# A change to a kernel

A Trainium2 kernel in Tile for eight cores. Each change is traced through the code before it is run; then its result is given, and at the end why.

## The inputs

From the reference program:

~~~python
kernel_name = 'mk_conv_attn_hybrid_d2_conv_nchw256_52d0c3'
~~~

The reference program's inputs, by name, type and shape, before any split over the cores:

~~~text
x: bfloat16 [1, 256, 48, 48]
L0_conv_Wq: bfloat16 [256, 256]
L0_conv_bq: bfloat16 [256]
L0_conv_Wk: bfloat16 [256, 256]
L0_conv_bk: bfloat16 [256]
L0_conv_Wv: bfloat16 [256, 256]
L0_conv_bv: bfloat16 [256]
L0_conv_Wo: bfloat16 [256, 256]
L0_conv_bo: bfloat16 [256]
L1_attn_W0: bfloat16 [256, 256]
L1_attn_b0: bfloat16 [256]
L1_attn_Ws: bfloat16 [256, 64]
L1_attn_bs: bfloat16 [64]
L1_attn_Wqkv: bfloat16 [256, 768]
L1_attn_bqkv: bfloat16 [768]
L1_attn_Wout: bfloat16 [256, 256]
L1_attn_bout: bfloat16 [256]
L1_ffn_Wg: bfloat16 [256, 8]
L1_ffn_bg: bfloat16 [8]
L1_ffn_W1: bfloat16 [8, 256, 1024]
L1_ffn_b1: bfloat16 [8, 1024]
L1_ffn_W2: bfloat16 [8, 1024, 256]
L1_ffn_b2: bfloat16 [8, 256]
~~~

## The kernel

This version passes the check below. Lines that stand in the diff are not repeated here, as marked.

~~~python
import concourse.bass as bass
import concourse.tile as tile
from concourse import mybir
from concourse.masks import make_identity
ACT = mybir.ActivationFunctionType
ALU = mybir.AluOpType
AX = mybir.AxisListType
F32 = mybir.dt.float32
BF = mybir.dt.bfloat16
I32 = mybir.dt.int32
U32 = mybir.dt.uint32
PSUM = bass.MemoryType.PSUM
GROUPS = [list(range(8))]
NPX = 2304
# ... lines 15 to 24 stand in the diff
    nc = tc.nc
    X = ins["x"].rearrange("a c h w -> (a c) (h w)")
    OUT = outs[0].rearrange("a c h w -> (a c) (h w)")
# ... lines 28 to 34 stand in the diff
        nc.vector.memset(dum[:], 0.0)
        nc.scalar.activation(dum[:, 1:2], dum[:, 0:1], ACT.Exp)
        rows_e = cp.tile([6, 128], BF, name="rows_e")
        nc.scalar.dma_start(out=rows_e[0:2, :], in_=w["L0_conv_bk"].rearrange("(a n) -> a n", n=128))
        nc.scalar.dma_start(out=rows_e[2:6, :].rearrange("p (d n) -> p d n", d=2), in_=w["L0_conv_bq"].rearrange("(a b n) -> a b n", b=1, n=64).broadcast_to([4, 2, 64]))
        bvb = cp.tile([128, 256], BF, name="bvb")
        nc.scalar.dma_start(out=bvb[:], in_=vec("L0_conv_bv").broadcast_to([128, 256]))
        nhalf = cp.tile([128, 3, 1], F32, name="nhalf")
        nc.vector.memset(nhalf[:], -0.5)
# ... lines 44 to 49 stand in the diff
        nc.gpsimd.memset(gm[:], 0.125)
        nc.gpsimd.affine_select(out=gm[:], in_=gm[:], compare_op=ALU.is_ge, fill=0.0, base=0, pattern=[[-8, 16], [0, 8]], channel_multiplier=1)
        nc.gpsimd.affine_select(out=gm[:], in_=gm[:], compare_op=ALU.is_ge, fill=0.0, base=7, pattern=[[8, 16], [0, 8]], channel_multiplier=-1)
        def load2(name, n, eng):
            t = cp.tile([128, 2, n], BF, name="ld_" + name)
            eng.dma_start(out=t[:], in_=w[name].rearrange("(k p) n -> p k n", p=128))
            return t
        wk_n = load2("L0_conv_Wk", 256, nc.gpsimd)
        wq_n = load2("L0_conv_Wq", 256, nc.gpsimd)
        wv_n = load2("L0_conv_Wv", 256, nc.gpsimd)
        n_act = sum(c[2] for c in XCH)
        gmb = cp.tile([128, 128], F32, name="gmb")
        nc.gpsimd.tensor_scalar_mul(gmb[:], gm[:].rearrange("p a b -> p (a b)"), (NPX - n_act) / NPX)
# ... lines 63 to 74 stand in the diff
        wqkv_n = load2("L1_attn_Wqkv", 768, nc.sync)
        wout_n = load2("L1_attn_Wout", 256, nc.sync)
        wg_n = load2("L1_ffn_Wg", 8, nc.sync)
        rows = cp.tile([66, 128], BF, name="rows")
        nc.sync.dma_start(out=rows[0:64, :], in_=w["L1_ffn_b1"].rearrange("e (a n) -> (e a) n", n=128))
        nc.sync.dma_start(out=rows[64:66, :], in_=w["L1_attn_b0"].rearrange("(a n) -> a n", n=128))
        def loadrow(name, n):
            t = cp.tile([1, n], BF, name="row_" + name)
            nc.sync.dma_start(out=t[:], in_=vec(name))
            return t
        bo_r = loadrow("L0_conv_bo", 256)
        bout_r = loadrow("L1_attn_bout", 256)
        bs_r = loadrow("L1_attn_bs", 64)
        bqkv_r = loadrow("L1_attn_bqkv", 768)
        bg_r = loadrow("L1_ffn_bg", 8)
        b2n = cp.tile([8, 256], BF, name="b2n")
# ... lines 91 to 99 stand in the diff
        b0st = wk.tile([128, nblk, 6], F32, name="b0st")
        b1st = wk.tile([128, len(XCH), 6], F32, name="b1st")
        st = wk.tile([128, 4], F32, name="gst")
        blk = 0
        for c, (off, n, a) in enumerate(XCH):
            nc.scalar.activation(junk[:, 0:a], xs[:, 1, off:off + a], ACT.Copy, accum_out=aacc[:, c, 0:1])
            nc.scalar.activation(junk[:, 0:a], xs[:, 1, off:off + a], ACT.Square, accum_out=aacc[:, c, 1:2])
            m = (n + 511) // 512
            for j in range(m):
                nc.vector.bn_stats(b0st[:, blk, :], xs[:, 0, off + j * (n // m):off + (j + 1) * (n // m)])
                blk += 1
            nc.vector.bn_stats(b1st[:, c, :], xs[:, 1, off + a:off + n])
# ... lines 112 to 121 stand in the diff
        woT = cp.tile([128, 2, 256], BF, name="woT")
        w0T = cp.tile([128, 2, 256], BF, name="w0T")
        cole = cp.tile([128, 6], F32, name="cole")
        cols = cp.tile([128, 64], F32, name="cols")
        b0c = cp.tile([128, 2], BF, name="b0c")
        wsf = cp.tile([128, 2, 64], BF, name="wsf")
        bws = cp.tile([1, 64], BF, name="bws")
        bwsb = cp.tile([TT, 64], F32, name="bwsb")
        wq2 = cp.tile([128, 2, 768], BF, name="wq2")
# ... lines 131 to 206 stand in the diff
                        runs.append([c, u, j, 1])
                for c, u, j, m in runs:
# ... lines 209 to 232 stand in the diff
                    for k in range(2):
                        nc.tensor.matmul(ps[:, c, :], w0T[:, k, c * 128:(c + 1) * 128], ws_n[:, k, :], start=k == 0, stop=k == 1)
                nc.vector.tensor_copy(wsf[:], ps[:])
            def fold_bs():
                ps = pj([1, 64])
                for k in range(2):
                    nc.tensor.matmul(ps[:], b0c[:, k:k + 1], ws_n[:, k, :], start=k == 0, stop=k == 1)
                nc.vector.tensor_tensor(bws[:], ps[:], bs_r[:], ALU.add)
                ps = pj([TT, 64])
                nc.tensor.matmul(ps[:], ones[0:1, 0:TT], bws[:], start=True, stop=True)
                nc.vector.tensor_copy(bwsb[:], ps[:])
            def fold_qkv(c, m):
                ps = pj([128, 384])
                for k in range(2):
                    nc.tensor.matmul(ps[:], w0T[:, k, c * 128:(c + 1) * 128], wqkv_n[:, k, m * 384:(m + 1) * 384], start=k == 0, stop=k == 1)
                nc.vector.tensor_copy(wq2[:, c, m * 384:(m + 1) * 384], ps[:])
            def fold_bq(m):
                ps = pj([1, 384])
                for k in range(2):
                    nc.tensor.matmul(ps[:], b0c[:, k:k + 1], wqkv_n[:, k, m * 384:(m + 1) * 384], start=k == 0, stop=k == 1)
                nc.vector.tensor_tensor(bq2r[:, m * 384:(m + 1) * 384], ps[:], bqkv_r[:, m * 384:(m + 1) * 384], ALU.add)
            def late_cols():
                ps = pj([128, 66], BF)
                nc.tensor.transpose(ps[:], rows[:], idb[:66, :66])
                nc.vector.tensor_copy(cols[:], ps[:, 0:64])
                nc.vector.tensor_copy(b0c[:], ps[:, 64:66])
            def late_const():
                make_identity(nc, idf[:])
                nc.gpsimd.memset(mask4[:], 1.0)
                nc.gpsimd.affine_select(out=mask4[:], in_=mask4[:], compare_op=ALU.is_ge, fill=0.0, base=0, pattern=[[-32, 4], [0, 64]], channel_multiplier=1)
                nc.gpsimd.affine_select(out=mask4[:], in_=mask4[:], compare_op=ALU.is_ge, fill=0.0, base=31, pattern=[[32, 4], [0, 64]], channel_multiplier=-1)
                nc.gpsimd.memset(woutm[:], 0.0)
                for b in range(4):
                    r = slice(b * 32, b * 32 + 32)
                    nc.gpsimd.tensor_copy(woutm[r, :, b, :], wout_n[r, :, :])
                nc.gpsimd.memset(sel[:], 1.0)
                nc.gpsimd.affine_select(out=sel[:], in_=sel[:], compare_op=ALU.is_equal, fill=0.0, base=0, pattern=[[-1, 8], [0, 128]], channel_multiplier=1)
# ... lines 270 to 321 stand in the diff
                r = wk.tile([TT, 3, 1], F32, name=tag + "r")
                for i in range(3):
                    nc.vector.bn_stats(st[:, i, :], ti(i))
                    nc.vector.bn_aggr(mv[:, i, :], st[:, i, :])
                nc.gpsimd.tensor_scalar_add(r[:], mv[:, :, 1:2], 1e-5)
                nc.gpsimd.tensor_tensor(r[:], r[:], nhalf[0:TT], ALU.pow)
                return mv, r
            def transpose_tokens(src, name):
                dst = wk.tile([128, 2, T], BF, name=name)
                for k in range(2):
                    ps = pm([128, T], BF)
                    for i in range(3):
                        nc.tensor.transpose(ps[:, i * TT:(i + 1) * TT], src[:, i, k * 128:(k + 1) * 128], idb[:TT, :TT])
                    copy2(k, dst[:, k, :], ps[:])
                return dst
            mv1, r1 = ln_stats("la")
            x1 = wk.tile([TT, 3, 256], BF, name="x1")
            for i in range(3):
                nc.vector.tensor_scalar(x1[:, i, :], ti(i), mv1[:, i, 0:1], None, ALU.subtract)
            for i in range(3):
                nc.tensor.matmul(ti(i), ones[0:1, 0:TT], bout_r[:], start=False, stop=False, skip_group_check=True)
            x1T = transpose_tokens(x1, "x1T")
            ps = pm([TT, 3, 64])
            for i in range(3):
                for k in range(2):
                    nc.tensor.matmul(ps[:, i, :], x1T[:, k, i * TT:(i + 1) * TT], wsf[:, k, :], start=k == 0, stop=k == 1)
            sl = wk.tile([TT, 3, 64], F32, name="sl")
            for i in range(3):
                nc.vector.scalar_tensor_tensor(sl[:, i, :], ps[:, i, :], r1[:, i, :], bwsb[:], ALU.mult, ALU.add)
            mx = wk.tile([TT, 3, 1], F32, name="mx")
            nc.vector.tensor_reduce(mx[:], sl[:], AX.X, ALU.max, negate=True)
            se = wk.tile([TT, 3, 64], BF, name="se")
            sm = wk.tile([TT, 3, 1], F32, name="sm")
            for i in range(3):
                nc.scalar.activation(se[:, i, :], sl[:, i, :], ACT.Exp, bias=mx[:, i, :], accum_out=sm[:, i, :])
            smr = wk.tile([TT, 3, 1], F32, name="smr")
            nc.vector.reciprocal(sm[:], sm[:])
            nc.vector.tensor_tensor(smr[:], sm[:], r1[:], ALU.mult)
            swr = wk.tile([TT, 3, 64], BF, name="swr")
            nc.vector.tensor_tensor(swr[:], se[:], smr[:].broadcast_to([TT, 3, 64]), ALU.mult)
            sw = wk.tile([TT, 3, 64], BF, name="sw")
            nc.vector.tensor_tensor(sw[:], se[:], sm[:].broadcast_to([TT, 3, 64]), ALU.mult)
            zp = pm([128, 3, 64])
            for c in range(3):
                for i in range(3):
                    if c < 2:
                        nc.tensor.matmul(zp[:, c, :], x1[:, i, c * 128:(c + 1) * 128], swr[:, i, :], start=i == 0, stop=i == 2)
                    else:
                        nc.tensor.matmul(zp[:, c, :], ones[0:TT, :], sw[:, i, :], start=i == 0, stop=i == 2)
            zs = wk.tile([128, 192], BF, name="zs")
            nc.vector.tensor_copy(zs[:], zp[:].rearrange("p a b -> p (a b)"))
            zall = wk.tile([128, 8, 192], BF, name="zall")
            with tc.collective(replica_groups=GROUPS, shared_outs=[zall[:]], sems=1) as cc:
                (recv,) = cc.sems
                inc = cc.remote_dma_broadcast_einops(zall[:], zs[:], remote_sem=recv, repeat="R p f -> S p R f")
                cc.wait_inc(recv, inc, acquire=[zall[:]])
            swT = wk.tile([64, T], BF, name="swT")
            ps = pm([64, T], BF)
            for i in range(3):
                nc.tensor.transpose(ps[:, i * TT:(i + 1) * TT], sw[:, i, :], idb[:TT, :TT])
            nc.scalar.copy(swT[:], ps[:])
            zsum = pm([128, 3, 64])
            for r in range(8):
                nc.tensor.matmul(zsum[:].rearrange("p a b -> p (a b)"), idb[:], zall[:, r, :], start=r == 0, stop=r == 7)
            zb = wk.tile([128, 3, 64], BF, name="zb")
            nc.scalar.copy(zb[:], zsum[:])
            den = wk.tile([128, 64], F32, name="den")
            nc.vector.tensor_scalar_add(den[:], zsum[:, 2, :], 1e-9)
            rden = wk.tile([128, 1, 64], F32, name="rden")
            nc.vector.reciprocal(rden[:, 0, :], den[:])
            mr = wk.tile([128, 4, 64], F32, name="mr")
            nc.vector.tensor_tensor(mr[:], mask4[:], rden[:].broadcast_to([128, 4, 64]), ALU.mult)
            qk = pm([128, 6, 64])
            for n in (2, 3, 0, 1, 4, 5):
                for k in range(2):
                    nc.tensor.matmul(qk[:, n, :], wq2[:, k, n * 128:(n + 1) * 128], zb[:, k, :], start=k == 0, stop=False)
                nc.tensor.matmul(qk[:, n, :], bq2r[:, n * 128:(n + 1) * 128], zb[0:1, 2, :], start=False, stop=True)
            kT2 = wk.tile([128, 2, 64], BF, name="kT2")
            nc.vector.tensor_tensor(kT2[:], qk[:, 2:4, :], rden[:].broadcast_to([128, 2, 64]), ALU.mult)
            qm = wk.tile([128, 2, 4, 64], BF, name="qm")
            for n in range(2):
                nc.vector.tensor_tensor(qm[:, n], qk[:, n:n + 1, :].broadcast_to([128, 4, 64]), mr[:], ALU.mult)
            vT = wk.tile([128, 2, 64], BF, name="vT")
            nc.vector.tensor_tensor(vT[:], qk[:, 4:6, :], rden[:].broadcast_to([128, 2, 64]), ALU.mult)
            sc = pm([128, 4, 64])
            for b in range(4):
                for n in range(2):
                    nc.tensor.matmul(sc[n * 64:(n + 1) * 64, b, :], qm[:, n, b, :], kT2[:, n, :], start=True, stop=True)
            smx = wk.tile([128, 4, 1], F32, name="smx")
            nc.vector.tensor_reduce(smx[:], sc[:], AX.X, ALU.max)
            sd = wk.tile([128, 4, 64], F32, name="sd")
            nc.vector.tensor_tensor(sd[:], sc[:], smx[:].broadcast_to([128, 4, 64]), ALU.subtract)
            nc.scalar.activation(sd[:], sd[:], ACT.Exp, scale=32.0 ** -0.5)
            nc.scalar.activation(dum[:, 1:2], sd[0:1, 0, 0:1], ACT.Gelu)
            sz = wk.tile([128, 4, 1], F32, name="sz")
            nc.vector.tensor_reduce(sz[:], sd[:], AX.X, ALU.add)
            nc.vector.reciprocal(sz[:], sz[:])
            sa = wk.tile([128, 4, 64], BF, name="sa")
            nc.vector.tensor_tensor(sa[:], sd[:], sz[:].broadcast_to([128, 4, 64]), ALU.mult)
            vw = wk.tile([128, 2, 2, 256], BF, name="vw")
            for g in range(2):
                ps = pm([128, 2, 256])
                for n in range(2):
                    for b in range(2):
                        nc.tensor.matmul(ps[b * 64:(b + 1) * 64, n, :], vT[:, n, :], woutm[:, n, 2 * g + b, :], start=True, stop=True)
                nc.scalar.copy(vw[:, g], ps[:])
            aT = wk.tile([128, 2, 128], BF, name="aT")
            ps = pm([128, 2, 128], BF)
            for g in range(2):
                nc.tensor.transpose(ps[:, g, :], sa[:, 2 * g:2 * g + 2, :].rearrange("p a b -> p (a b)"), idb[:])
            nc.vector.tensor_copy(aT[:], ps[:])
            mp = pm([64, 256])
            for g in range(2):
                for n in range(2):
                    nc.tensor.matmul(mp[:], aT[:, g, n * 64:(n + 1) * 64], vw[:, g, n, :], start=g == 0 and n == 0, stop=g == 1 and n == 1)
            ms = wk.tile([64, 256], BF, name="ms")
            nc.vector.tensor_copy(ms[:], mp[:])
            for i in range(3):
                nc.tensor.matmul(ti(i), swT[:, i * TT:(i + 1) * TT], ms[:], start=False, stop=i > 0, skip_group_check=True)
            mv2, r2 = ln_stats("lf")
            t1 = wk.tile([TT, 3, 256], F32, name="t1")
            for i in range(3):
                nc.scalar.copy(t1[:, i, :], ti(i))
            x2 = wk.tile([TT, 3, 256], BF, name="x2")
# ... lines 446 to 452 stand in the diff
            lg = pm([TT, 3, 8])
            for i in range(3):
                for k in range(2):
                    nc.tensor.matmul(lg[:, i, :], x2T[:, k, i * TT:(i + 1) * TT], wg_n[:, k, :], start=k == 0, stop=False)
                nc.tensor.matmul(lg[:, i, :], ones[0:1, 0:TT], bg_r[:], start=False, stop=True)
            lgs = wk.tile([TT, 3, 8], F32, name="lgs")
            nc.vector.tensor_copy(lgs[:], lg[:])
            t8 = wk.tile([TT, 3, 8], F32, name="t8")
            i8 = wk.tile([TT, 3, 8], U32, name="i8")
            for i in range(3):
                nc.vector.max_with_indices(t8[:, i, :], i8[:, i, :], lgs[:, i, :])
            i8f = wk.tile([TT, 3, 2], F32, name="i8f")
            nc.vector.tensor_copy(i8f[:], i8[:, :, 0:2])
            dlt = wk.tile([TT, 3, 1], F32, name="dlt")
            nc.vector.tensor_tensor(dlt[:], t8[:, :, 0:1], t8[:, :, 1:2], ALU.subtract)
            gw = wk.tile([TT, 3, 2], F32, name="gw")
            nc.scalar.activation(dlt[:], dlt[:], ACT.Tanh, scale=0.5)
            nc.vector.tensor_scalar(gw[:, :, 0:1], dlt[:], 0.5, 0.5, ALU.mult, ALU.add)
            nc.vector.tensor_scalar(gw[:, :, 1:2], dlt[:], -0.5, 0.5, ALU.mult, ALU.add)
            wd0 = wk.tile([TT, 3, 8], F32, name="wd0")
            wd = wk.tile([TT, 3, 8], BF, name="wd")
            for i in range(3):
                nc.vector.tensor_scalar(wd0[:, i, :], iot[:], i8f[:, i, 0:1], gw[:, i, 0:1], ALU.is_equal, ALU.mult)
                nc.vector.tensor_scalar(lgs[:, i, :], iot[:], i8f[:, i, 1:2], gw[:, i, 1:2], ALU.is_equal, ALU.mult)
            nc.vector.tensor_tensor(wd[:], wd0[:], lgs[:], ALU.add)
            wdp = pm([8, T], BF)
            for i in range(3):
                nc.tensor.transpose(wdp[:, i * TT:(i + 1) * TT], wd[:, i, :], idb[:TT, :TT])
            wdT = wk.tile([8, T], BF, name="wdT")
            nc.vector.tensor_copy(wdT[:], wdp[:])
            wb = wk.tile([128, 8, T], BF, name="wb")
            for e in range(8):
                ps = pm([128, T])
                nc.tensor.matmul(ps[:], sel[:, e, :], wdT[:], start=True, stop=True)
                nc.vector.tensor_copy(wb[:, e, :], ps[:])
            for c in range(2):
                nc.tensor.matmul(accs[c][:, 0:T], b2n[:, c * 128:(c + 1) * 128], wdT[:], start=False, stop=False, skip_group_check=True)
            def up(m):
                e, t = divmod(m, 8)
                hp = pb.tile([128, T], F32, name="hp", bufs=3)
                for k in range(2):
                    nc.tensor.matmul(hp[:], w1[:, e, k, t * 128:(t + 1) * 128], x2T[:, k, :], start=k == 0, stop=k == 1)
                hs = fp.tile([128, T], BF, name="hs")
                nc.scalar.activation(hs[:], hp[:], ACT.Gelu, bias=cols[:, m:m + 1])
                hw = fp.tile([128, T], BF, name="hw")
                nc.vector.tensor_tensor(hw[:], hs[:], wb[:, e, :], ALU.mult)
                return hw
            def down(m, hw):
                e, t = divmod(m, 8)
                for c in range(2):
                    nc.tensor.matmul(accs[c][:, 0:T], w2[:, e, t, c * 128:(c + 1) * 128], hw[:], start=False, stop=m == 63, skip_group_check=True)
            q = []
            for m in range(64):
                q.append(up(m))
                if m >= 2:
                    down(m - 2, q[m - 2])
            down(62, q[62])
            down(63, q[63])
            fo = wk.tile([128, 2, T], BF, name="fo")
            nc.vector.tensor_copy(fo[:, 0, :], accs[0][:, 0:T])
            nc.scalar.copy(fo[:, 1, :], accs[1][:, 0:T])
            fall = wk.tile([128, 8, 2, T], BF, name="fall")
            with tc.collective(replica_groups=GROUPS, shared_outs=[fall[:]], sems=1) as cc:
                (recv,) = cc.sems
                inc = cc.remote_dma_broadcast_einops(fall[:].rearrange("p r c n -> p r (c n)"), fo[:].rearrange("p c n -> p (c n)"), remote_sem=recv, repeat="R p f -> S p R f")
                cc.wait_inc(recv, inc, acquire=[fall[:]])
            for c in range(2):
                (nc.sync, nc.scalar)[c].dma_start(out=OUT[c * 128:(c + 1) * 128, :].rearrange("p (r n) -> p r n", r=8), in_=fall[:, :, c, :])
~~~

## The check

Each version is built for the chip and then run in the instruction-level simulator with its race detector on. The run must end, and the outputs must be finite and agree with the reference within bounds. A version can fail by a data race, a semaphore race, a deadlock, NaN or inf, wrong values, a read of memory that it has not written, or a refusal by the build. The simulator fills memory that was never written with NaN and refuses most reads of bytes that still belong to an earlier tile. Tile gives a tile its slot at its first write; tiles of one tag take their slots in the order in which the code first writes them, while other ready work may be reordered; a deadlock over slots is found when the kernel is built.

## Change 1, to the kernel above

~~~diff
--- before.py
+++ after.py
@@ -15,10 +15,10 @@
 T = 288
 NQ = 1152
 TT = 96
-PER = 5
-NPOS = 432
-NSLOT = (NPOS + PER - 1) // PER
-XCH = ((0, 768, 480), (768, 640, 416), (1408, 512, 320), (1920, 384, 256))
+QT = 9
+NSLOT = 81
+SH = 256
+XCH = ((0, 448, 288), (448, 704, 448), (1152, 704, 448), (1856, 448, 288))
 def input_shard_spec():
     return {}
 def kernel(tc, ins, outs):
@@ -28,7 +28,7 @@
     w = {k: ins[k][:] for k in ins}
     def vec(name):
         return w[name].rearrange("(a n) -> a n", a=1)
-    with tc.tile_pool(name="const", bufs=1) as cp, tc.tile_pool(name="work", bufs=1) as wk, tc.tile_pool(name="psT", bufs=2, space=PSUM) as pt:
+    with tc.tile_pool(name="const", bufs=1) as cp, tc.tile_pool(name="work", bufs=1) as wk, tc.tile_pool(name="psT", bufs=1, space=PSUM) as pt:
         def pj(shape, dt=F32):
             return pt.tile(shape, dt, name="pj", tag="pj")
         dum = wk.tile([1, 2], F32, name="dum")
@@ -44,6 +44,8 @@
         xs = cp.tile([128, 2, NPX], BF, name="xs")
         for off, n, a in XCH:
             nc.sync.dma_start(out=xs[:, :, off:off + n], in_=X[:, off:off + n].rearrange("(k p) n -> p k n", p=128))
+        wz = cp.tile([128, 512], BF, name="wz")
+        nc.vector.memset(wz[:], 0.0)
         idb = cp.tile([128, 128], BF, name="idb")
         make_identity(nc, idb[:])
         gm = cp.tile([128, 16, 8], F32, name="gm")
@@ -63,12 +65,21 @@
         gmc = cp.tile([128, 128], F32, name="gmc")
         nc.gpsimd.tensor_scalar_mul(gmc[:], gm[:].rearrange("p a b -> p (a b)"), 1.0 / NPX)
         pid = nc.sync.partition_id()
-        xo = cp.tile([128, 2, T], BF, name="xo")
-        nc.sync.dma_start(out=xo[:], in_=X[:, bass.ds(pid * T, T)].rearrange("(k p) n -> p k n", p=128))
+        xc = cp.tile([128, 2, 2 * SH + T], BF, name="xc")
+        nc.sync.dma_start(out=xc[:, :, 0:SH], in_=X[:, bass.ds(pid * SH + SH, SH)].rearrange("(k p) n -> p k n", p=128))
+        nc.sync.dma_start(out=xc[:, :, 2 * SH:2 * SH + T], in_=X[:, bass.ds(pid * T, T)].rearrange("(k p) n -> p k n", p=128))
+        nc.sync.dma_start(out=xc[:, :, SH:2 * SH], in_=X[:, 0:SH].rearrange("(k p) n -> p k n", p=128))
+        xo = xc[:, :, 2 * SH:2 * SH + T]
         ones = cp.tile([128, 128], BF, name="ones")
         nc.gpsimd.memset(ones[:], 1.0)
-        va = cp.tile([128, 72, 65], BF, name="va")
-        nc.gpsimd.memset(va[:, :, 64:65], 1.0)
+        kvo = cp.tile([128, 2, 516], BF, name="kvo")
+        kvs = cp.tile([128, 2, 516], BF, name="kvs")
+        kvg = [cp.tile([128, 8, 516], BF, name="kvg%d" % i) for i in range(2)]
+        def vview(t, i):
+            return t[:, i, 256:516].rearrange("p (h d) -> p h d", h=4)
+        for t in (kvo, kvs):
+            for i in range(2):
+                nc.gpsimd.memset(vview(t, i)[:, :, 64:65], 1.0)
         wo_n = load2("L0_conv_Wo", 256, nc.sync)
         w0_n = load2("L1_attn_W0", 256, nc.sync)
         ws_n = load2("L1_attn_Ws", 64, nc.sync)
@@ -91,9 +102,6 @@
         nc.sync.dma_start(out=b2n[:], in_=w["L1_ffn_b2"])
         w1 = cp.tile([128, 8, 2, 1024], BF, name="w1")
         w2 = cp.tile([128, 8, 8, 256], BF, name="w2")
-        for e in range(8):
-            nc.sync.dma_start(out=w1[:, e], in_=w["L1_ffn_W1"][e].rearrange("(k p) n -> p k n", p=128))
-            nc.sync.dma_start(out=w2[:, e], in_=w["L1_ffn_W2"][e].rearrange("(k p) n -> p k n", p=128))
         junk = wk.tile([128, 512], BF, name="junk")
         aacc = wk.tile([128, len(XCH), 2], F32, name="aacc")
         nblk = sum((n + 511) // 512 for _, n, _ in XCH)
@@ -112,10 +120,9 @@
         for h, b in enumerate((b0st, b1st)):
             nc.vector.bn_aggr(st[:, 2 * h:2 * h + 2], b[:])
             nc.vector.scalar_tensor_tensor(st[:, 2 * h + 1:2 * h + 2], st[:, 2 * h:2 * h + 1], st[:, 2 * h:2 * h + 1], st[:, 2 * h + 1:2 * h + 2], ALU.mult, ALU.add)
-        kt = cp.tile([128, 2, NPX], BF, name="kt")
-        xn = cp.tile([128, 2, NPX], BF, name="xn")
-        xon = cp.tile([128, 2, T], BF, name="xon")
-        qd = cp.tile([128, NQ], BF, name="qd")
+        xn = cp.tile([128, 2, 2 * SH + T], BF, name="xn")
+        qd = cp.tile([128, QT, 4, 32], BF, name="qd")
+        qdf = qd[:].rearrange("p t h n -> p (t h n)")
         wqT = cp.tile([128, 2, 256], BF, name="wqT")
         wkT = cp.tile([128, 2, 256], BF, name="wkT")
         wvT = cp.tile([128, 2, 256], BF, name="wvT")
@@ -131,76 +138,98 @@
         bq2r = cp.tile([1, 768], BF, name="bq2r")
         woutm = cp.tile([128, 2, 4, 256], BF, name="woutm")
         mask4 = cp.tile([128, 4, 64], BF, name="mask4")
-        osb = wk.tile([TT, 3, 4, 64], BF, name="osb")
+        osb = wk.tile([128, QT, 64], BF, name="osb")
         sel = cp.tile([8, 8, 128], BF, name="sel")
         iot = cp.tile([TT, 8], F32, name="iot")
         idf = cp.tile([128, 128], F32, name="idf")
         with tc.tile_pool(name="psA", bufs=2, space=PSUM) as pa, tc.tile_pool(name="pexp", bufs=3) as pe:
-            def transpose_w(dst, src, eng):
-                ps = pj([128, 2, 256], BF)
+            def big(shape=(128, 2, 512), dt=F32):
+                return pa.tile(list(shape), dt, name="s", tag="s")
+            def warm(n, ps):
+                for _ in range(n):
+                    nc.tensor.matmul(ps[:, 0, :], wz[:, 0:128], wz[:], start=True, stop=True)
+            def transpose_w(dst, src, eng, ps):
                 for co in range(2):
                     for ci in range(2):
                         nc.tensor.transpose(ps[:, ci, co * 128:(co + 1) * 128], src[:, co, ci * 128:(ci + 1) * 128], idb[:])
                 eng(dst[:], ps[:])
-            ps = pj([128, 6], BF)
-            nc.tensor.transpose(ps[:], rows_e[:], idb[:6, :6])
-            nc.vector.tensor_copy(cole[:], ps[:])
-            transpose_w(wkT, wk_n, nc.scalar.copy)
-            transpose_w(wqT, wq_n, nc.scalar.copy)
-            gps = pa.tile([128, 4], F32, name="gps", tag="s")
-            nc.tensor.matmul(gps[:, 0:2], gm[:].rearrange("p a b -> p (a b)"), st[:, 0:2], start=True, stop=True)
-            for c in range(len(XCH)):
-                nc.tensor.matmul(gps[:, 2:4], gmc[:], aacc[:, c, :], start=c == 0, stop=False)
-            nc.tensor.matmul(gps[:, 2:4], gmb[:], st[:, 2:4], start=False, stop=True)
+            op = pa.tile([128, 3, 512], F32, name="o", tag="o", bufs=1)
+            warm(13, big())
+            nc.tensor.matmul(op[:, 1, 0:6], rows_e[:], idb[:6, :6], start=True, stop=True)
+            nc.vector.tensor_copy(cole[:], op[:, 1, 0:6])
+            transpose_w(wkT, wk_n, nc.scalar.copy, pj([128, 2, 256], BF))
+            transpose_w(wqT, wq_n, nc.scalar.copy, big([128, 2, 256], BF))
+            gps = op[:, 0, 0:4]
+            for c in range(len(XCH) - 1):
+                nc.tensor.matmul(gps[:, 2:4], gmc[:], aacc[:, c, :], start=c == 0, stop=False, skip_group_check=True)
+            nc.tensor.matmul(gps[:, 0:2], gm[:].rearrange("p a b -> p (a b)"), st[:, 0:2], start=False, stop=True, skip_group_check=True)
+            nc.tensor.matmul(gps[:, 2:4], gmb[:], st[:, 2:4], start=False, stop=False, skip_group_check=True)
+            nc.tensor.matmul(gps[:, 2:4], gmc[:], aacc[:, len(XCH) - 1, :], start=False, stop=True, skip_group_check=True)
             gs = wk.tile([128, 2, 2], F32, name="gs")
-            nc.vector.tensor_copy(gs[:].rearrange("p a b -> p (a b)"), gps[:])
+            nc.vector.tensor_copy(gs[:].rearrange("p a b -> p (a b)"), gps)
             ve = wk.tile([128, 2, 1], F32, name="gve")
             nc.vector.tensor_tensor(ve[:], gs[:, :, 0:1], gs[:, :, 0:1], ALU.mult)
             nc.vector.scalar_tensor_tensor(ve[:], gs[:, :, 1:2], 1e-5, ve[:], ALU.add, ALU.subtract)
             gr = wk.tile([128, 2, 1], F32, name="gr")
             nc.gpsimd.tensor_tensor(gr[:], ve[:], nhalf[:, 0:2, :], ALU.pow)
-            def norm(dst, src, eng):
-                for h in range(2):
-                    eng.tensor_scalar(dst[:, h], src[:, h], gs[:, h, 0:1], gr[:, h, :], ALU.subtract, ALU.mult)
-            def proj_k(j, co):
-                sl = slice(j * 384, (j + 1) * 384)
-                if co == 0:
-                    norm(xn[:, :, sl], xs[:, :, sl], nc.vector)
-                ps = pj([128, 384])
-                for k in range(2):
-                    nc.tensor.matmul(ps[:], wkT[:, k, co * 128:(co + 1) * 128], xn[:, k, sl], start=k == 0, stop=k == 1)
-                nc.vector.tensor_scalar_add(kt[:, co, sl], ps[:], cole[:, co:co + 1])
-            def proj_v(i):
-                ps = pj([128, 256])
-                for k in range(2):
-                    nc.tensor.matmul(ps[:], xn[:, k, i * 128:(i + 1) * 128], wvT[:, k, :], start=k == 0, stop=k == 1)
-                nc.vector.tensor_tensor(va[:, 4 * i:4 * i + 4, 0:64], ps[:].rearrange("p (h d) -> p h d", h=4), bvb[:].rearrange("p (h d) -> p h d", h=4), ALU.add)
-            def queries(h):
-                ps = pj([128, T])
+            transpose_w(wvT, wv_n, nc.scalar.copy, pj([128, 2, 256], BF))
+            warm(6, big())
+            for h in range(2):
+                nc.vector.tensor_scalar(xn[:, h], xc[:, h], gs[:, h, 0:1], gr[:, h, :], ALU.subtract, ALU.mult)
+            def proj_k(ps, off, co):
+                for k in range(2):
+                    nc.tensor.matmul(ps, wkT[:, k, co * 128:(co + 1) * 128], xn[:, k, off:off + SH], start=k == 0, stop=k == 1)
+            def evac_k(dst, ps, co, eng):
+                out, in_ = dst[:, :, co * 128:(co + 1) * 128], ps.rearrange("p (a n) -> p a n", a=2)
+                if eng is nc.scalar:
+                    nc.scalar.activation(out, in_, ACT.Identity, bias=cole[:, co:co + 1])
+                else:
+                    eng.tensor_scalar_add(out, in_, cole[:, co:co + 1])
+            def proj_v(dst, ps, off, i):
+                for k in range(2):
+                    nc.tensor.matmul(ps, xn[:, k, off + i * 128:off + (i + 1) * 128], wvT[:, k, :], start=k == 0, stop=k == 1)
+                nc.vector.tensor_tensor(vview(dst, i)[:, :, 0:64], ps.rearrange("p (h d) -> p h d", h=4), bvb[:].rearrange("p (h d) -> p h d", h=4), ALU.add)
+            sa_, sb_ = big(), big()
+            qps = [op[:, 0, 0:T], op[:, 1, 0:T], op[:, 2, 0:T], pj([128, 512])[:, 0:T]]
+            proj_k(sa_[:, 0, 0:SH], SH, 0)
+            evac_k(kvs, sa_[:, 0, 0:SH], 0, nc.vector)
+            for h in range(4):
                 for k in range(2):
                     for d in range(2):
-                        nc.tensor.matmul(ps[d * 64:(d + 1) * 64, :], wqT[:, k, h * 64:(h + 1) * 64], xon[:, k, :], start=k == 0, stop=k == 1)
-                if h < 2:
-                    nc.scalar.activation(qd[:, h * T:(h + 1) * T], ps[:], ACT.Identity, bias=cole[:, 2 + h:3 + h])
+                        nc.tensor.matmul(qps[h][d * 64:(d + 1) * 64, :], wqT[:, k, h * 64:(h + 1) * 64], xn[:, k, 2 * SH:2 * SH + T], start=k == 0, stop=k == 1)
+                out, in_ = qd[:, :, h, :], qps[h].rearrange("p (t n) -> p t n", n=32)
+                if h % 2 == 0:
+                    nc.scalar.activation(out, in_, ACT.Identity, bias=cole[:, 2 + h:3 + h])
                 else:
-                    nc.vector.tensor_scalar_add(qd[:, h * T:(h + 1) * T], ps[:], cole[:, 2 + h:3 + h])
-            norm(xon[:], xo[:], nc.gpsimd)
-            proj_k(0, 0)
-            for h in range(4):
-                queries(h)
-            transpose_w(wvT, wv_n, nc.vector.tensor_copy)
-            proj_v(0)
-            proj_k(0, 1)
-            proj_v(1)
-            proj_v(2)
-            o = pa.tile([128, 2, 512], F32, name="o", bufs=1)
-            def tiles(n):
-                return range(n * PER, min((n + 1) * PER, NPOS))
+                    nc.vector.tensor_scalar_add(out, in_, cole[:, 2 + h:3 + h])
+            for co in range(2):
+                proj_k(sb_[:, 0, co * SH:(co + 1) * SH], 0, co)
+                evac_k(kvo, sb_[:, 0, co * SH:(co + 1) * SH], co, nc.vector)
+            for i in range(2):
+                proj_v(kvo, sb_[:, 1, i * 256:(i + 1) * 256], 0, i)
+            for i in range(2):
+                proj_v(kvs, pj([128, 512])[:, 0:256], SH, i)
+            proj_k(sa_[:, 1, 0:SH], SH, 1)
+            evac_k(kvs, sa_[:, 1, 0:SH], 1, nc.vector)
+            with tc.collective(replica_groups=GROUPS, shared_outs=[kvg[0][:], kvg[1][:]], sems=2) as cc:
+                incs = [cc.remote_dma_broadcast_einops(kvg[i][:], kvo[:, i, :], remote_sem=cc.sems[i], repeat="R p f -> S p R f") for i in range(2)]
+                for i in range(2):
+                    cc.wait_inc(cc.sems[i], incs[i], acquire=[kvg[i][:]])
+            nc.gpsimd.tensor_copy(w1[:, :, 0, 0:1], kvg[1][:, :, 0:1])
+            nc.gpsimd.tensor_copy(w2[:, :, 0, 0:1], kvg[1][:, :, 0:1])
+            for e in range(8):
+                nc.sync.dma_start(out=w1[:, e], in_=w["L1_ffn_W1"][e].rearrange("(k p) n -> p k n", p=128))
+                nc.sync.dma_start(out=w2[:, e], in_=w["L1_ffn_W2"][e].rearrange("(k p) n -> p k n", p=128))
+            o = pa.tile([128, 3, 512], F32, name="o", tag="o", bufs=1)
+            def key_tile(i):
+                if i < 2:
+                    return kvs[:, i, :]
+                return kvg[(i - 2) // 8][:, (i - 2) % 8, :]
             def scores(n):
-                s = pa.tile([128, 2, 512], F32, name="s", tag="s")
+                s = big()
                 runs = []
-                for c, p in enumerate(tiles(n)):
-                    u, j = divmod(p, 12)
+                for c in range(4):
+                    u, j = divmod(4 * n + c, QT)
                     if runs and runs[-1][1] == u:
                         runs[-1][3] += 1
                     else:
@@ -209,24 +238,34 @@
                     i, co = divmod(u, 2)
                     for r in range(2):
                         h = slice(r * 64, r * 64 + 64)
-                        nc.tensor.matmul(s[:, r, c * TT:(c + m) * TT], kt[h, co, i * 128:(i + 1) * 128], qd[h, j * TT:(j + m) * TT], start=True, stop=True)
+                        nc.tensor.matmul(s[:, r, c * 128:(c + m) * 128], key_tile(i)[h, co * 128:(co + 1) * 128], qdf[h, j * 128:(j + m) * 128], start=True, stop=True)
                 return s
-            def oslot(j):
-                pos = (j % 3) * 4 + j // 3
-                return o[0:TT, pos // 7, (pos % 7) * 65:(pos % 7) * 65 + 65]
+            def oslot(g, j):
+                if g == 0:
+                    b, x = (0, j) if j < 7 else (2, j - 7)
+                else:
+                    b, x = (2, j - 1) if j in (3, 4) else (1, j if j < 3 else j - 2)
+                return o[:, b, x * 65:x * 65 + 65]
             def pv(n, p):
-                for c, t in enumerate(tiles(n)):
-                    u, j = divmod(t, 12)
-                    i, co = divmod(u, 2)
-                    for r in range(2):
-                        nc.tensor.matmul(oslot(j), p[:, r, c * TT:(c + 1) * TT], va[:, 4 * i + 2 * co + r, :], start=(u == 0 and r == 0 and j in (0, 2)), stop=(u == 35 and r == 1), skip_group_check=True)
+                for r in range(2):
+                    for c in range(4):
+                        u, j = divmod(4 * n + c, QT)
+                        i, co = divmod(u, 2)
+                        v0 = 256 + (2 * co + r) * 65
+                        for g in range(2):
+                            h = slice(g * 64, g * 64 + 64)
+                            first = u == 0 and r == 0 and (j == 0 or (g == 1 and j == 3))
+                            nc.tensor.matmul(oslot(g, j), p[h, r, c * 128:(c + 1) * 128], key_tile(i)[h, v0:v0 + 65], start=first, stop=(u == 35 and r == 1), skip_group_check=True)
             work = {}
-            for j in range(1, 6):
-                at = 14 * j - 12
-                work.setdefault(at, []).append(lambda j=j: proj_k(j, 0))
-                work.setdefault(at + 2, []).append(lambda j=j: proj_k(j, 1))
-                for v in range(3):
-                    work.setdefault(at + 4 + 2 * v, []).append(lambda i=3 * j + v: proj_v(i))
+            def wo_T():
+                wop = wk.tile([128, 2, 256], BF, name="wop")
+                for co in range(2):
+                    nc.gpsimd.tensor_copy(wop[:, co, :].rearrange("p (m a d) -> p m a d", a=2, m=2), wo_n[:, co, :].rearrange("p (a m d) -> p m a d", a=2, m=2))
+                ps = pj([128, 2, 256], BF)
+                for co in range(2):
+                    for m in range(2):
+                        nc.tensor.transpose(ps[:, m, co * 128:(co + 1) * 128], wop[:, co, m * 128:(m + 1) * 128], idb[:])
+                nc.vector.tensor_copy(woT[:], ps[:])
             def fold_s():
                 ps = pj([128, 2, 64])
                 for c in range(2):
@@ -270,52 +309,49 @@
                 iot_i = cp.tile([TT, 8], I32, name="iot_i")
                 nc.gpsimd.iota(iot_i[:], pattern=[[1, 8]], base=0, channel_multiplier=0)
                 nc.gpsimd.tensor_copy(iot[:], iot_i[:])
-            late = [late_cols, late_const, lambda: transpose_w(woT, wo_n, nc.vector.tensor_copy), lambda: transpose_w(w0T, w0_n, nc.vector.tensor_copy), fold_s, fold_bs]
+            late = [late_cols, late_const, wo_T, lambda: transpose_w(w0T, w0_n, nc.vector.tensor_copy, pj([128, 2, 256], BF)), fold_s, fold_bs]
             late += [lambda c=c, m=m: fold_qkv(c, m) for c in range(2) for m in range(2)] + [lambda: fold_bq(0), lambda: fold_bq(1)]
             for i, f in enumerate(late):
                 work.setdefault(12 + 5 * i, []).append(f)
-            tt = []
-            def preload():
-                tt.append(pj([TT, 2, 256]))
-                tt.append(pj([TT, 2, 256]))
-                for i in range(3):
-                    for k in range(2):
-                        nc.tensor.matmul(tt[i // 2][:, i % 2, k * 128:(k + 1) * 128], xo[:, k, i * TT:(i + 1) * TT], idb[:], start=(i % 2 == 0 and k == 0), stop=False, skip_group_check=True)
-                    nc.tensor.matmul(tt[i // 2][:, i % 2, :], ones[0:1, 0:TT], bo_r[:], start=False, stop=False, skip_group_check=True)
-            work.setdefault(80, []).append(preload)
             ss = {0: scores(0), 1: scores(1)}
             for n in range(NSLOT):
-                m = len(tiles(n)) * TT
-                p = pe.tile([128, 2, PER * TT], BF, name="p")
-                s = ss.pop(n)
-                nc.scalar.activation(p[:, :, 0:m], s[:, :, 0:m], ACT.Exp, scale=0.125)
+                p = pe.tile([128, 2, 512], BF, name="p")
+                nc.scalar.activation(p[:], ss.pop(n)[:], ACT.Exp, scale=0.125)
                 if n + 2 < NSLOT:
                     ss[n + 2] = scores(n + 2)
                 pv(n, p)
                 for f in work.get(n, ()):
                     f()
-            def ti(i):
-                return tt[i // 2][:, i % 2, :]
-            rd = wk.tile([TT, 12, 1], F32, name="rd")
-            osf = osb[:].rearrange("p i h d -> p (i h) d")
-            for b, (lo, hi) in enumerate(((0, 7), (7, 12))):
-                ob = o[0:TT, b, 0:(hi - lo) * 65].rearrange("p (j d) -> p j d", d=65)
-                nc.vector.reciprocal(rd[:, lo:hi], ob[:, :, 64:65])
-                nc.vector.tensor_tensor(osf[:, lo:hi], ob[:, :, 0:64], rd[:, lo:hi].broadcast_to([TT, hi - lo, 64]), ALU.mult)
-        with tc.tile_pool(name="psB", bufs=2, space=PSUM) as pb, tc.tile_pool(name="ffn", bufs=4) as fp:
+            rd = wk.tile([128, QT, 1], F32, name="rd")
+            os_ = wk.tile([128, QT, 65], F32, name="os")
+            nc.scalar.copy(os_[:, 0:7, :].rearrange("p a b -> p (a b)"), o[:, 0, 0:455])
+            nc.scalar.copy(os_[:, 7:9, :].rearrange("p a b -> p (a b)"), o[:, 2, 0:130])
+            for lo, hi, b, x in ((0, 3, 1, 0), (5, 9, 1, 3), (3, 5, 2, 2)):
+                nc.vector.tensor_tensor(os_[:, lo:hi, :].rearrange("p a b -> p (a b)"), o[:, b, x * 65:(x + hi - lo) * 65], os_[:, lo:hi, :].rearrange("p a b -> p (a b)"), ALU.add)
+            nc.vector.reciprocal(rd[:], os_[:, :, 64:65])
+            nc.vector.tensor_tensor(osb[:], os_[:, :, 0:64], rd[:].broadcast_to([128, QT, 64]), ALU.mult)
+        with tc.tile_pool(name="psU", bufs=1, space=PSUM) as pu, tc.tile_pool(name="psB", bufs=2, space=PSUM) as pb, tc.tile_pool(name="ffn", bufs=4) as fp:
             def pm(shape, dt=F32):
                 return pb.tile(shape, dt, name="m", tag="m", bufs=3)
             def copy2(k, dst, src):
                 (nc.vector.tensor_copy, nc.scalar.copy)[k](dst, src)
-            oT = wk.tile([128, 2, T], BF, name="oT")
-            for k in range(2):
-                ps = pm([128, T], BF)
-                for i in range(3):
-                    nc.tensor.transpose(ps[:, i * TT:(i + 1) * TT], osb[:, i, 2 * k:2 * k + 2, :].rearrange("p a b -> p (a b)"), idb[:TT, :TT])
-                copy2(k, oT[:, k, :], ps[:])
-            for i in range(3):
-                for k in range(2):
-                    nc.tensor.matmul(ti(i), oT[:, k, i * TT:(i + 1) * TT], woT[:, k, :], start=False, stop=False, skip_group_check=True)
+            tt = [pj([TT, 512]), pu.tile([TT, 512], F32, name="pu", tag="pu")]
+            def ti(i):
+                return tt[i // 2][:, (i % 2) * 256:(i % 2) * 256 + 256]
+            for i in range(3):
+                for k in range(2):
+                    nc.tensor.matmul(ti(i)[:, k * 128:(k + 1) * 128], xo[:, k, i * TT:(i + 1) * TT], idb[:], start=(i % 2 == 0 and k == 0), stop=False, skip_group_check=True)
+                nc.tensor.matmul(ti(i), ones[0:1, 0:TT], bo_r[:], start=False, stop=False, skip_group_check=True)
+            oT = wk.tile([128, 2, QT, 32], BF, name="oT")
+            for k, (lo, hi) in enumerate(((0, 6), (6, 9))):
+                ps = pm([128, 6, 2, 32])
+                for t in range(lo, hi):
+                    for a in range(2):
+                        nc.tensor.matmul(ps[a * 64:(a + 1) * 64, t - lo].rearrange("p m n -> p (m n)"), osb[:, t, :], idb[:, a * 64:(a + 1) * 64], start=True, stop=True)
+                copy2(k, oT[:, :, lo:hi, :].rearrange("p m t n -> p t m n"), ps[:, 0:hi - lo])
+            for i in range(3):
+                for k in range(2):
+                    nc.tensor.matmul(ti(i), oT[:, k, 3 * i:3 * i + 3, :].rearrange("p t n -> p (t n)"), woT[:, k, :], start=False, stop=False, skip_group_check=True)
             def ln_stats(tag):
                 st = wk.tile([TT, 3, 6], F32, name=tag + "st")
                 mv = wk.tile([TT, 3, 2], F32, name=tag + "mv")
@@ -446,7 +482,7 @@
             for i in range(3):
                 nc.vector.tensor_scalar(x2[:, i, :], ti(i), mv2[:, i, 0:1], r2[:, i, :], ALU.subtract, ALU.mult)
             x2T = transpose_tokens(x2, "x2T")
-            accs = [pj([128, 512]) for c in range(2)]
+            accs = [pj([128, 512]), pu.tile([128, 512], F32, name="pu", tag="pu")]
             for c in range(2):
                 for i in range(3):
                     nc.tensor.matmul(accs[c][:, i * TT:(i + 1) * TT], t1[:, i, c * 128:(c + 1) * 128], idf[:TT, :TT], start=i == 0, stop=False, skip_group_check=True)
~~~

### Trace

**Step 1. Hunks in order.**
- Constants: `QT = 9`, `NSLOT = 81`, `SH = 256`, a new `XCH`. Pool `psT` goes from 2 slots to 1.
- `wz`: a zero bf16 tile for warm-up matmuls.
- `xc` (800 columns) replaces `xo`, which becomes a view of it. `va` gives way to `kvo`, `kvs`, `kvg[0..1]`.
- The loads of `w1` and `w2` move below a new collective.
- `kt` and `xon` go; `xn` shrinks; `qd` becomes `[128, 9, 4, 32]`.
- `osb` becomes `[128, 9, 64]`. The prologue uses tags `s`, `o`, `pj`; a collective with two semaphores is added.
- `scores`, `oslot`, `pv` work on 128-query tiles, with `pv` split into two 64-row halves.
- `wo_T` permutes Wo; the preload goes; `os_` merges the halves.
- Pool `psU` is added; `tt`, `oT`, `accs` change.

**Step 2. Statistics chunks.** The chunks are 448+704+704+448 = 2304 columns. Offsets 0, 448, 1152 and 1856 match. For n=704, m=2 gives 352-column blocks, within 512. Largest `a` is 448, within `junk`'s 512. `n_act` is 1472, and `gmb` derives its weight from it, so the pooled statistics keep their meaning.

**Step 3. PSUM totals.** In the first phase `pj` takes 1 bank, `s` takes 2 slots × 2 banks, and `o` takes 3: 8. In the second `pj` 1, `pu` 1, `m` 3, `hp` 3: 8. Both fit exactly.

**Step 4. Can one `pj` slot deadlock?** First writes run: `wkT`, `wvT`, `qps[3]`, two for `kvs`, the late jobs, `tt[0]`, `accs[0]`. `qps[3]` is allocated early but written only at h=3, when `wvT` has been copied out. In `fold_bs` the first `ps` is read into `bws` before the second is written. `accs[0]` is written from `t1`, after `x2` has read `ti(i)`; nothing later reads `tt`. No cycle; `pu` follows the same order.

**Step 5. Tag `s`.** First writes: warm(13), the `wqT` transpose, warm(6), `sa_`, `sb_`, then scores 0 and 1. `sa_`'s last writer, `proj_k(sa_[:, 1, 0:SH], SH, 1)`, stands before `scores(0)` and depends on nothing from it. `op` is last read by the query copies, before `o`'s first write in `pv(0)`. Closed.

**Step 6. Flags in `op`.** Bank 0: `gps[:, 2:4]` opens with `start=c == 0` and clears the bank's bits. `gps[:, 0:2]` then comes with `start=False`, finds clear bits and overwrites, as the Trainium skill's page PSUM — Partial Sum Buffer describes. Both are TensorE instructions in one bank of one tile, kept in queue order. `qps[0]` later overwrites this bank, after `gs` has been copied; the overlap orders that. `rows_e` against `idb[:6, :6]` gives [128, 6] in bank 1, complete before `qps[1]`.

**Step 7. Inputs to keys and values.** `pid * SH + SH` spans 256..512 on core 0 and 2048..2304 on core 7. With `X[:, 0:SH]` all 2304 keys occur once. `evac_k` fills columns 0..255 of both tiles; `proj_v` fills four 64-column runs from 256, and the memset writes the 65th of each. Every byte of `kvo[:, i, :]` sent out is written. `kvs` gets co 0 and later co 1. Operands are PSUM with VectorE or ScalarE; GpSimd touches only SBUF.

**Step 8. Collective.** `kvg[i]` is [128, 8, 516] and the source [128, 516], fitting `"R p f -> S p R f"`. Each transfer has its own semaphore and `wait_inc` with its own `acquire`. Is a weight load able to race the GpSimd copies? `w1[:, :, 0, 0:1]` is [128, 8, 1], like its source; each later DMA of `w1[:, e]` overlaps one written element and waits for it. The DMA then replaces that element, so values stay right.

**Step 9. Score indices.** 36 × 9 = 324 = 4 × 81. Slot 0: u=0, j=0..3, one run. Slot 2: positions 8..11, so u=0 j=8, then u=1 j=0..2. Slot 80: 320..323, u=35, j=5..8. u=35 gives i=17, `kvg[1]`, core 7. All 512 columns of both banks are written before the Exp. The two row halves r write different banks.

**Step 10. Start bits of `o`.** Slot 0 at r=0: (g0, j0) opens bank 0, (g1, j0) bank 1, (g1, j3) bank 2. The first g0 use of bank 2 is j=7 in slot 1, with clear bits. Nine slots × two halves have disjoint columns: bank 0 holds 7, bank 1 holds 7, bank 2 holds g0 j7, j8 at x=0, 1 and g1 j3, j4 at x=2, 3. 7 × 65 = 455 fits 512.

**Step 11. Do row tiles collide in bank 2?** The TensorE page says matmuls on different row groups overlap, and the PSUM page says two row tiles must not be in one bank together. Most neighbours are g0 in bank 0 and g1 in bank 1. At j=7, 8, g0 is in bank 2 and g1 in bank 1; at j=3, 4, g0 is in bank 0 and g1 in bank 2. The closest meeting is slot 1 (j=4..7). At its r change the order is g0 j7 (bank 2), g1 j7 (bank 1), g0 j4 (bank 0), g1 j4 (bank 2). The last has to follow g1 j7 on its own row tile, which was issued after the equally long g0 j7. Matmuls start and complete in order, so the two bank-2 writes are spaced by about one matmul. No semaphore separates them. It is a narrow margin, and a detector demanding an explicit order would object.

**Step 12. Merge.** `os_` takes 0:7 from bank 0 and 7:9 from bank 2 columns 0:130. It adds bank 1 x=0..2 to 0:3, x=3..6 to 5:9, and bank 2 x=2, 3 to 3:5. That matches `oslot`. Each add has one PSUM input.

**Step 13. Head permutation.** `osb` partition is h·32+n. The identity matmul with columns a·64.. puts head 2a+m, dimension d at partition a·64+d, place (m, n). `wop` reorders (a m d) to (m a d), so `woT[:, m]` rows are (a, d) of head 2a+m. Products agree. `ps` is 1536 bytes; ranges 0..5 and 6..8 cover nine tiles. `oT[:, k, 3 * i:3 * i + 3, :]` is 96 tokens, i.e. 96i onward.

**Step 14. Late work and space.** Twelve late jobs end at slot 67, below 81. `w0T` precedes `fold_s`. SBUF removals (`kt`, `va`, larger `xn`, `xo`, `xon`) are near 30 KB and additions near 31 KB, small growth. `ti(i)` slices are 256 columns of one bank, with start on i=0 and i=2, k=0; bank bits behave as needed.

**Step 15. Weighing.** No certain fault was found. The riskiest new access is g1 j4 against g0 j7 in bank 2, closed by `b, x = (2, j - 1) if j in (3, 4) else ...`, which keeps another matmul of the same row half between them. The second risk is the two-semaphore collective, closed by the separate `cc.wait_inc(cc.sems[i], incs[i], acquire=[kvg[i][:]])`. The forecast is a pass, with a bank conflict as the main alternative.

Verdict before the run: it passes the check (chance of passing: 71 in 100).

### Result

The version failed with a data race.

~~~text
concourse.bass_interp.WorkerRaceCondition: Worker process crashed during simulation: 1 (exit code 1), 2 (exit code 1), 3 (exit code 1), 4 (exit code 1), 5 (exit code 1), 6 (exit code 1), 7 (exit code 1), 8 (exit code 1)
Worker 1 raised bass_rust.PsumBankConflict: PSUM bank conflict (core 0): PE WRITE(o_369) and the earlier PE WRITE(o_369) both use PSUM bank 3, partitions 0-31, and nothing orders them: the earlier instruction is PE instruction #196 and engine PE is only synchronized with PE instructions through #144. PSUM collision: two Tensor Engine matmuls from different row tiles (stationary operands at SBUF partitions 64 and 0, tiling mode 64x128) write the same PSUM bank quadrant (partitions 0-127 and 0-127) without ordering. The PE array runs different row tiles of one tiling mode concurrently; on trn2 t [cut]
Prior Instruction I-405 :  PE Matmult out=[dt.float32@o_369_set+1219:[[1536, 128], [1, 65]]] in=[dt.bfloat16@kvs_148_set+66304:[[1032, 64], [1, 65]], dt.bfloat16@p_399_set+65536:[[1024, 64], [1, 128]]] start_tensor_calc=False stop_tensor_calc=False tile_size=(64, 128) tile_position=(64, 0) ldweights=False  layer=timed_kernel
Current Instruction I-410 :  PE Matmult out=[dt.float32@o_369_set+1024:[[1536, 128], [1, 65]]] in=[dt.bfloat16@kvs_148_set+256:[[1032, 64], [1, 65]], dt.bfloat16@p_399_set+384:[[1024, 64], [1, 128]]] start_tensor_calc=False stop_tensor_calc=False tile_size=(64, 128) tile_position=(0, 0) ldweights=False  layer=timed_kernel
Prior Instruction Traceback:
File "kernel.py", line 322, in kernel
pv(n, p)
File "kernel.py", line 258, in pv
nc.tensor.matmul(oslot(g, j), p[h, r, c * 128:(c + 1) * 128], key_tile(i)[h, v0:v0 + 65], start=first, stop=(u == 35 and r == 1), skip_group_check=True)
~~~

## Trying a fix

Step 11 reached this place and relied on spacing. `o_369_set+1219` is bank 2, x=3, thus g1 j4; `+1024` is x=0, thus g0 j7. Both belong to slot 1, r=0, on row tiles at 64 and 0. PE #196 is synchronized only through #144, so spacing is no order. The two row halves need separate banks.

~~~diff
--- before.py
+++ after.py
@@ -242,8 +242,5 @@
                 return s
             def oslot(g, j):
-                if g == 0:
-                    b, x = (0, j) if j < 7 else (2, j - 7)
-                else:
-                    b, x = (2, j - 1) if j in (3, 4) else (1, j if j < 3 else j - 2)
+                b, x = (g, j) if j < 7 else (2, j - 7)
                 return o[:, b, x * 65:x * 65 + 65]
             def pv(n, p):
@@ -253,7 +250,7 @@
                         i, co = divmod(u, 2)
                         v0 = 256 + (2 * co + r) * 65
-                        for g in range(2):
-                            h = slice(g * 64, g * 64 + 64)
-                            first = u == 0 and r == 0 and (j == 0 or (g == 1 and j == 3))
+                        for g in range(2 if j < 7 else 1):
+                            h = slice(g * 64, g * 64 + 64) if j < 7 else slice(0, 128)
+                            first = u == 0 and r == 0 and j in (0, 7)
                             nc.tensor.matmul(oslot(g, j), p[h, r, c * 128:(c + 1) * 128], key_tile(i)[h, v0:v0 + 65], start=first, stop=(u == 35 and r == 1), skip_group_check=True)
             work = {}
@@ -327,5 +324,5 @@
             nc.scalar.copy(os_[:, 0:7, :].rearrange("p a b -> p (a b)"), o[:, 0, 0:455])
             nc.scalar.copy(os_[:, 7:9, :].rearrange("p a b -> p (a b)"), o[:, 2, 0:130])
-            for lo, hi, b, x in ((0, 3, 1, 0), (5, 9, 1, 3), (3, 5, 2, 2)):
+            for lo, hi, b, x in ((0, 7, 1, 0),):
                 nc.vector.tensor_tensor(os_[:, lo:hi, :].rearrange("p a b -> p (a b)"), o[:, b, x * 65:(x + hi - lo) * 65], os_[:, lo:hi, :].rearrange("p a b -> p (a b)"), ALU.add)
             nc.vector.reciprocal(rd[:], os_[:, :, 64:65])
~~~

Bank 0 now receives only rows 0-63, bank 1 only rows 64-127, and bank 2 only full 128-row products for j=7, 8. Each bank is opened once, at j=0 or j=7, and PSUM stays at eight banks. The merge adds bank 1 to 0:7; 7:9 are already complete sums. The remaining risks are the switch between half-row and full-row matmuls and a fault hidden behind slot 1, above all in the collective. A pass is more likely than not. Chance of passing: 77 in 100.

The patched version passed the check.

The run confirms that the patch cures the reported conflict and that nothing hidden stops the check; the version was not run on a chip. It gives up the row split for j=7 and 8. "PE #196 is synchronized only through #144" misreads the message: #196 is the earlier write, and engine PE is synchronized through #144. "The two row halves need separate banks" is too strong: an explicit order would also do. `scores` already separates its row halves by bank.

## Why change 1 failed

The deciding rule is in the message and on the Trainium skill's page "PSUM — Partial Sum Buffer": different row tiles of one tiling mode may not access one bank at the same time, and software must synchronize them. Before the change, `pv` used `p[:, r, ...]`, all 128 rows, so its writes to `o` came from no split row tiles.

That page measured errors or wrong sums when such writes overlap. Whether these two, with four matmuls between them, would overlap on a chip was not run, so harm stays unclear.

The trace in hindsight. Step 11 reached the place and wrote "No semaphore separates them", but relied on "Matmuls start and complete in order, so the two bank-2 writes are spaced by about one matmul." Spacing was taken for ordering, though the page it cites asks software to synchronize different row tiles. The r change that it names is the closest meeting, but two matmuls stand between its bank-2 writes (g1 j7 and g0 j4). The reported pair comes earlier, inside r=0 of the same slot, with g1 j4 issued before g0 j7.

Step 15 repeated the mistake when it took an intervening matmul of the same row half as closing the risk. Step 10 showed disjoint columns, which does not prevent a bank conflict.

Step 14's totals were off: the removals it names come to about 26.9 kB, and the new tiles together with the wider `p` to about 28.6 kB. Growth is still small, so this changed nothing, and the patched version adds no tile.

To carry over. When a change splits a matmul's contraction into row halves, list for each PSUM bank which halves write it; two halves that write the same partition quadrant of one bank need an explicit ordering, which disjoint columns or intervening matmuls do not supply.
